# A change to a kernel

A Trainium2 kernel in raw Bass. Each change is traced through the code before it is run; then its result is given, and at the end why.

## The inputs

From the reference program:

~~~python
kernel_name = 'mk_flamingo_gated_d1_seqx_r2_70ffd4'
~~~

The reference program's inputs, by name, type and shape:

~~~text
x: float32 [2, 2048, 512]
ctx_1024: float32 [2, 128, 512]
g_xattn: float32 [1]
g_ffn: float32 [1]
L0_xattn_Wq: float32 [512, 512]
L0_xattn_Wk: float32 [512, 512]
L0_xattn_Wv: float32 [512, 512]
L0_xattn_Wo: float32 [512, 512]
L0_xattn_bq: float32 [512]
L0_xattn_bk: float32 [512]
L0_xattn_bv: float32 [512]
L0_xattn_bo: float32 [512]
L0_ffn_k0: bool [1024, 2048]
L0_ffn_k1: bool [2048, 2048]
L0_ffn_k2: bool [2048, 512]
L0_ffn_s0: float32 []
L0_ffn_s1: float32 []
L0_ffn_s2: float32 []
~~~

## The kernel

This version passes the check below. Parts that the changes do not touch are left out, as marked.

~~~python
from contextlib import ExitStack
import concourse.bass as bass
from concourse import mybir
P = 128
def gated_block_kernel(nc: bass.Bass, x, ctx, g_xattn, g_ffn, Wq, Wk, Wv, Wo, bq, bk, bv, bo,
                       k0, k1, k2, s0, s1, s2, out):
    f32, f16, f8, u8 = mybir.dt.float32, mybir.dt.float16, mybir.dt.float8e5, mybir.dt.uint8
    ALU = mybir.AluOpType
    ACT = mybir.ActivationFunctionType
    AX = mybir.AxisListType
    TOKENS, D = x.shape
    KEYS_ALL = ctx.shape[0]
    BATCHES = KEYS_ALL // P
    F = k1.shape[0]
    HEAD = 32
    HEADS = D // HEAD
    KT = D // P
    FT = F // P
    G = HEADS // 4
    CHUNK = 512
    TT = CHUNK // P
    CHUNKS = TOKENS // CHUNK
    PER_BATCH = CHUNKS // BATCHES
    U = G * TT
    VW = 2 * HEAD + 2
    EPS = 1e-5
    XS = 64.0
    WS = 256.0
    VS = 16.0
    PS = 1024.0
    W1S = 2.0 ** -11
    OUTS = 4.0 / (XS / 2 * W1S)
# ... lines 33 to 53 stand in the diff
        weave(FIRST_UNIT + 4 * u + 4, "PV", u)
# ... lines 55 to 64 stand in the diff
        FIRST_ITEMS += [("T1", t)] + ([("N1", t + 2)] if t + 2 < TT else [])
    FIRST_ITEMS += [("Q", 0), ("Q", 1)]
    for k in range(U + 2):
        FIRST_ITEMS += [("S", k)] if k < U else []
        FIRST_ITEMS += [("T", k - 1)] if 0 <= k - 1 < U else []
        FIRST_ITEMS += [("PV", k - 2)] if 0 <= k - 2 < U else []
        FIRST_ITEMS += [("Q", k // 4 + 1)] if k in (5, 9) else []
# ... lines 72 to 76 left out
    ON_PE = ("T1", "Q", "S", "T", "PV", "CT", "WO", "T2")
    LOOP_BANK = {item: 6 + n % 2 for n, item in enumerate(i for i in LOOP_ITEMS if i[0] in ON_PE)}
    KIND_BANKS = {"T1": (6, 7), "Q": (0, 1), "S": (2, 3), "T": (6, 7), "PV": (4, 5),
                  "CT": (0, 1), "WO": (2, 3), "T2": (6, 7)}
    FIRST_BANK = {item: KIND_BANKS[item[0]][item[1] % 2] for item in FIRST_ITEMS if item[0] in ON_PE}
    def user_before(items, bank, item):
        before = [i for i in items[:items.index(item)] if bank.get(i) == bank[item]]
        return before[-1] if before else None
    es = ExitStack()
    with es:
        def sb(name, shape, dt):
            return es.enter_context(nc.sbuf_tensor(name, shape, dt))
        def sem(name):
            return es.enter_context(nc.semaphore(name))
# ... lines 91 to 93 left out
        Wq_hi, Wq_lo = sb("Wq_hi", [P, KT, D], f16), sb("Wq_lo", [P, KT, D], f16)
        Wo_hi, Wo_lo = sb("Wo_hi", [P, KT, D], f16), sb("Wo_lo", [P, KT, D], f16)
        Kst = sb("Kst", [P, HEADS, BATCHES, P], f16)
        V = sb("V", [P, BATCHES, HEADS, VW], f16)
        ident = sb("ident", [P, P], f32)
        scal = sb("scal", [P, 5], f32)
        c = sb("c", [P, 16], f32)
# ... lines 101 to 109 stand in the diff
        hT_hi, hT_lo = hT[:, 0], hT[:, 1]
        Qf = sb("Qf", [P, CHUNK], f32)
        Qhl = sb("Qhl", [P, 2, 2, CHUNK], f16)
        Qst = sb("Qst", [P, 2, 4, CHUNK], f16)
        Pf = sb("Pf", [P, 2, 4 * P], f32)
        PT_hi, PT_lo = sb("PT_hi", [P, 2, 4 * P], f16), sb("PT_lo", [P, 2, 4 * P], f16)
        pvs = sb("pvs", [P, 2, 4, 2 * HEAD], f32)
# ... lines 117 to 120 left out
        h1_hi, h1_lo = sb("h1_hi", [P, 2, CHUNK], f16), sb("h1_lo", [P, 2, CHUNK], f16)
        stats = sb("stats", [P, TT, 6], f32)
        mv = sb("mv", [P, TT, 2], f32)
        rstd = sb("rstd", [P, TT], f32)
        var_eps = sb("var_eps", [P, TT], f32)
        minus_one = sb("minus_one", [P, 1], f32)
        halves = sb("halves", [P, 2, TT], f32)
        nmax = sb("nmax", [P, 2, 4], f32)
        rden = sb("rden", [P, 2, 4], f32)
# ... lines 130 to 136 stand in the diff
        k2_u = hT[:, :, :, :].rearrange("p a k n -> p (a k n)").bitcast(u8).rearrange(
            "p (k n) -> p k n", k=FT)
# ... lines 139 to 150 stand in the diff
        const_tanh, const_step = sem("const_tanh"), sem("const_step")
# ... lines 152 to 157 stand in the diff
        x_loaded, r_copied, out_stored = sem("x_loaded"), sem("r_copied"), sem("out_stored")
        var_ready, mv_ready, rstd_ready = sem("var_ready"), sem("mv_ready"), sem("rstd_ready")
        ln_step, xn_ready, xn_turned, xt_hi, xt_lo = (sem(n) for n in (
            "ln_step", "xn_ready", "xn_turned", "xt_hi", "xt_lo"))
        q_done, q_split, q_lo = sem("q_done"), sem("q_split"), sem("q_lo")
        q_stacked = [sem("q_stacked0"), sem("q_stacked1")]
        s_done, s_max, p_ready, p_turned, pt_hi, pt_lo = (sem(n) for n in (
            "s_done", "s_max", "p_ready", "p_turned", "pt_hi", "pt_lo"))
        pv_done, recip_done, pv_scaled, attn_ready = (sem(n) for n in (
            "pv_done", "recip_done", "pv_scaled", "attn_ready"))
        c_turned, ct_hi, ct_lo, wo_done, xb_ready, x1_ready = (sem(n) for n in (
            "c_turned", "ct_hi", "ct_lo", "wo_done", "xb_ready", "x1_ready"))
        ffn_done, ffn_hi, ffn_lo, l2_done, out_ready = (sem(n) for n in (
            "ffn_done", "ffn_hi", "ffn_lo", "l2_done", "out_ready"))
        NX, NU, NT, NG, NF, NLN, NR = 2 * TT, U, TT, G, 2 * FT, 2 * TT, 1 + TT
        STACKS = 16 * 16
        STACK_USES = G // 2
        def nth(chunk, per_chunk, n):
            return chunk * per_chunk + (n + 1)
        tanh_x, tanh_f, _, fin_part, sgn0, sgn1, h_scale, w1_a, w1_b, fin, wo_scale, abs0, abs1 = (
            c[:, n:n + 1] for n in range(13))
        def wait_apart(engine, semaphore, value):
            engine.wait_ge(semaphore, value)
            engine.nop(nofuse=True)
# ... lines 182 to 213 stand in the diff
                                     Qhl[32 * j:32 * j + 32, g % 2, r % 2, :])\
                          .then_inc(q_stacked[g % 2], 16)
            def keep_x1(a):
# ... lines 217 to 250 stand in the diff
            pool.memset(V[:, :, :, :], 1.0).then_inc(v_ones, 1)
            pool.wait_ge(ident_zero, 1)
            pool.affine_select(out=ident[:, :], in_=ident[:, :], compare_op=ALU.not_equal, fill=1.0,
                               base=0, pattern=[[-1, P]], channel_multiplier=1).then_inc(ident_made, 1)
            def attend(item, a, first):
                kind, n = item
                if kind in ("LN", "WO"):
                    r, w = (0, slice(0, TT)) if kind == "LN" else (1 + n, slice(n, n + 1))
                    pool.wait_ge(mv_ready, nth(a, NR, r))
                    pool.tensor_tensor(var_eps[:, w], mv[:, w, 1], halves[:, 1, w], ALU.add)\
                        .then_inc(var_ready, 1)
# ... lines 262 to 270 stand in the diff
                    pool.tensor_tensor(
                        attn[:, t, g * P:(g + 1) * P].rearrange("p (j d) -> p j d", j=4),
# ... lines 273 to 279 stand in the diff
                attend(item, 1, False)
            for _, f0, f1 in LOOPS:
                with pool.Fori(f0, f1) as i:
                    for item in LOOP_ITEMS:
# ... lines 284 to 308 stand in the diff
                    bank = (FIRST_BANK if first else LOOP_BANK)[item]
                    dst = xT_hi if kind == "T1" else hT_hi
                    act.wait_ge(xn_turned, nth(a, NX, k))
                    nc.scalar.activation(dst[:, :, n * P:(n + 1) * P],
                                         banks[bank][:, :].rearrange("p (k n) -> p k n", k=KT),
                                         ACT.Copy, scale=XS if kind == "T1" else h_scale)\
                        .then_inc(xt_hi, 1)
# ... lines 316 to 323 stand in the diff
                        act.wait_ge(q_lo, nth(a, NG, n - 1))
                    nc.scalar.activation(Qf[:, :], bank[:, :], ACT.Identity, bias=bq_c[:, n:n + 1],
                                         scale=1 / (XS * WS)).then_inc(q_split, 1)
                if kind == "S":
                    bank = banks[(FIRST_BANK if first else LOOP_BANK)[item]]
                    act.wait_ge(s_max, nth(a, NU, n))
                    for j in range(4):
                        last = nc.scalar.activation(
                            Pf[:, n % 2, j * P:(j + 1) * P], bank[:, j * P:(j + 1) * P], ACT.Exp,
                            bias=nmax[:, n % 2, j:j + 1], scale=1.0)
                    last.then_inc(p_ready, 1)
                if kind == "T":
                    bank = banks[(FIRST_BANK if first else LOOP_BANK)[item]]
                    act.wait_ge(p_turned, nth(a, NU, n))
                    nc.scalar.activation(PT_hi[:, n % 2, :], bank[:, :], ACT.Copy, scale=PS)\
                        .then_inc(pt_hi, 1)
                if kind == "CT":
                    bank = banks[(FIRST_BANK if first else LOOP_BANK)[item]]
                    act.wait_ge(c_turned, nth(a, NT, n))
                    nc.scalar.activation(cT_hi[:, n % 2, :], bank[:, :], ACT.Copy).then_inc(ct_hi, 1)
            def feed(slot, f):
                kind, n, q = slot
                if kind == "L0" or (kind == "L1" and q == 3):
                    e = n + (FT if kind == "L1" else 0)
                    dst = h0_hi[:, n, :] if kind == "L0" else h1_hi[:, n % 2, :]
# ... lines 349 to 372 stand in the diff
            for s, slot in enumerate(SLOTS):
                if slot[0] == "L0" and slot[1] % 2 == 0:
                    k = slot[1] // 2
                    nc.scalar.activation(W1[:, k, :], k1_u[:, k, :], ACT.Identity, bias=w1_b,
                                         scale=w1_a, saturate=False).then_inc(w1_made[0], 1)
# ... lines 378 to 424 stand in the diff
            def normalise(a, k, src, t, first):
                if not (first and k < 2):
                    dve.wait_ge(xn_turned, nth(a, NX, k - 2))
                V_.tensor_scalar(xn[:, k % 2, :], src, mv[:, t, 0:1], rstd[:, t:t + 1],
                                 ALU.subtract, ALU.mult).then_inc(xn_ready, 1)
            def attend(item, a, first):
                kind, n = item
                bank = banks[(FIRST_BANK if first else LOOP_BANK)[item]] if kind in ON_PE else None
# ... lines 433 to 439 stand in the diff
                    last.then_inc(mv_ready, 1)
# ... lines 441 to 447 stand in the diff
                    dve.wait_ge(xt_hi, nth(a, NX, k))
                    V_.scalar_tensor_tensor(
                        out=lo[:, :, n * P:(n + 1) * P],
                        in0=bank[:, :].rearrange("p (k n) -> p k n", k=KT),
                        scalar=XS if kind == "T1" else h_scale, in1=hi[:, :, n * P:(n + 1) * P],
                        op0=ALU.mult, op1=ALU.subtract).then_inc(xt_lo, 1)
                if kind == "Q":
                    dve.wait_ge(q_split, nth(a, NG, n))
                    V_.tensor_tensor(Qhl[:, n % 2, 1, :], Qf[:, :], Qhl[:, n % 2, 0, :], ALU.subtract)\
                        .then_inc(q_lo, 1)
                if kind == "S":
                    dve.wait_ge(s_done, nth(a, NU, n))
                    V_.tensor_reduce(nmax[:, n % 2, :], bank[:, :].rearrange("p (j k) -> p j k", j=4),
                                     AX.X, ALU.max, negate=True).then_inc(s_max, 1)
                if kind == "T":
                    dve.wait_ge(pt_hi, nth(a, NU, n))
# ... lines 464 to 466 left out
                if kind == "PV":
                    v = bank[:, :].rearrange("p (j n) -> p j n", j=4)
                    dve.wait_ge(pv_done, nth(a, NU, n))
# ... lines 470 to 481 left out
                if kind == "WO":
                    dve.wait_ge(wo_done, nth(a, NT, n))
                    dve.wait_ge(xb_ready, nth(a, NT, n))
# ... lines 485 to 487 left out
                    dve.wait_ge(x1_ready, nth(a, NT, n))
                    V_.bn_stats(stats[:, n, :], X[:, n, :]).then_inc(ln_step, 1)
                    wait_apart(dve, ln_step, nth(a, NLN, TT + n))
                    V_.bn_aggr(mv[:, n, :], stats[:, n, :]).then_inc(mv_ready, 1)
# ... lines 492 to 494 left out
            def feed(slot, f):
                kind, n, q = slot
                if kind == "L0" or (kind == "L1" and q == 3):
                    e = n + (FT if kind == "L1" else 0)
                    hi, lo = (h0_hi[:, n, :], h0_lo[:, n, :]) if kind == "L0" else (
                        h1_hi[:, n % 2, :], h1_lo[:, n % 2, :])
                    dve.wait_ge(ffn_hi, nth(f, NF, e))
                    V_.scalar_tensor_tensor(out=lo, in0=banks[e % 2][:, :], scalar=0.0, in1=hi,
                                            op0=ALU.max, op1=ALU.subtract).then_inc(ffn_lo, 1)
                if kind == "L2" and n == FT - 1:
# ... lines 505 to 511 stand in the diff
                if item == ("Q", 0):
                    dve.wait_ge(w_hi, 1)
                    V_.scalar_tensor_tensor(out=Wq_lo[:, :, :].rearrange("p k n -> p (k n)"),
# ... lines 515 to 531 stand in the diff
                                            in1=Wo_hi[:, :, :].rearrange("p k n -> p (k n)"),
                                            op0=ALU.mult, op1=ALU.subtract).then_inc(w_lo, 1)
                if item == ("S", 4):
                    dve.wait_ge(k0_in, 32)
                if item[0] == "S" and item[1] in (4, 7, 10, 13):
                    make_w0(item[1] // 3 - 1)
# ... lines 538 to 540 left out
            dve.wait_ge(k1_in, 16)
            for s, slot in enumerate(SLOTS):
                if slot[0] == "L0" and slot[1] % 2 == 0:
# ... lines 544 to 546 left out
                    dve.wait_ge(w1_made[1], slot[1] // 2 + 1)
# ... lines 548 to 559 left out
        def _(pe):
            mm, turn = nc.tensor.matmul, nc.tensor.transpose
            pe.wait_ge(ident_made, 1)
            pe.wait_ge(ctx_in, 16)
            for b in range(BATCHES):
                for k in range(KT):
                    last = turn(banks[6 + b][:, k * P:(k + 1) * P], ctx_f[:, b, k * P:(k + 1) * P],
                                ident[:, :])
                last.then_inc(ctx_turned, 1)
            pe.wait_ge(ctx_taken, BATCHES)
            pe.wait_ge(wk_in, 16)
            for m in range(KT):
                for k in range(KT):
# ... lines 573 to 584 stand in the diff
                        "S": (p_ready, NU, n), "T": (pt_lo, NU, n), "PV": (pv_scaled, NU, n),
                        "CT": (ct_lo, NT, n), "WO": (x1_ready, NT, n)}[kind]
            def attend(item, a, batch, first):
                kind, n = item
                if kind not in ON_PE:
                    return
                if first:
                    bank, before, since = FIRST_BANK[item], user_before(FIRST_ITEMS, FIRST_BANK, item), a
                else:
                    bank, before, since = LOOP_BANK[item], user_before(LOOP_ITEMS, LOOP_BANK, item), a
# ... lines 595 to 599 left out
                bank = banks[bank]
                if kind in ("T1", "T2"):
                    k = n + (TT if kind == "T2" else 0)
                    pe.wait_ge(xn_ready, nth(a, NX, k))
                    for d in range(KT):
                        last = turn(bank[:, d * P:(d + 1) * P], xn[:, k % 2, d * P:(d + 1) * P],
                                    ident[:, :])
                    last.then_inc(xn_turned, 1)
                if kind == "Q":
                    if n == 0:
                        pe.wait_ge(xt_lo, nth(a, NX, TT - 1))
                    for k in range(KT):
                        w_h, w_l = (w[:, k, n * P:(n + 1) * P] for w in (Wq_hi, Wq_lo))
                        mm(bank[:, :], w_h, xT_hi[:, k, :], start=k == 0, stop=False)
                        mm(bank[:, :], w_h, xT_lo[:, k, :], start=False, stop=False)
                        last = mm(bank[:, :], w_l, xT_hi[:, k, :], start=False, stop=k == KT - 1)
# ... lines 616 to 623 stand in the diff
                    last.then_inc(s_done, 1)
                if kind == "T":
                    pe.wait_ge(p_ready, nth(a, NU, n))
                    for j in range(4):
                        last = turn(bank[:, j * P:(j + 1) * P], Pf[:, n % 2, j * P:(j + 1) * P],
                                    ident[:, :])
                    last.then_inc(p_turned, 1)
                if kind == "PV":
                    g, t = divmod(n, TT)
                    pe.wait_ge(pt_lo, nth(a, NU, n))
                    for j in range(4):
                        o, v = bank[:, j * P:j * P + VW - 1], V[:, batch, 4 * g + j, 0:VW - 1]
                        mm(o, PT_hi[:, n % 2, j * P:(j + 1) * P], v, start=True, stop=False)
                        last = mm(o, PT_lo[:, n % 2, j * P:(j + 1) * P], v, start=False, stop=True)
                    last.then_inc(pv_done, 1)
                if kind == "CT":
                    pe.wait_ge(attn_ready, nth(a, NU, (G - 1) * TT + n))
                    for k in range(KT):
                        last = turn(bank[:, k * P:(k + 1) * P], attn[:, n, k * P:(k + 1) * P],
                                    ident[:, :])
                    last.then_inc(c_turned, 1)
                if kind == "WO":
                    pe.wait_ge(ct_lo, nth(a, NT, n))
# ... lines 647 to 652 left out
            def feed(slot, f):
                kind, n, q = slot
                if kind == "L0":
# ... lines 656 to 659 left out
                    for k in range(KT):
                        w = W0[:, k, n * P:(n + 1) * P]
                        mm(banks[n % 2][:, :], w, hT_hi[:, k, :], start=k == 0, stop=False)
                        last = mm(banks[n % 2][:, :], w, hT_lo[:, k, :], start=False, stop=k == KT - 1)
                    last.then_inc(ffn_done, 1)
                if kind == "L1":
                    if q == 0:
                        wait_apart(pe, ffn_lo, nth(f, NF, FT + n - 2))
                    if n == 0:
                        wait_apart(pe, ffn_lo, nth(f, NF, 4 * q + 3))
                    for k in range(4 * q, 4 * q + 4):
                        w = W1[:, k, n * P:(n + 1) * P]
                        mm(banks[n % 2][:, :], w, h0_hi[:, k, :], start=k == 0, stop=False)
                        last = mm(banks[n % 2][:, :], w, h0_lo[:, k, :], start=False, stop=k == FT - 1)
                    if q == 3:
                        last.then_inc(ffn_done, 1)
                if kind == "L2":
                    wait_apart(pe, ffn_lo, nth(f, NF, FT + n))
                    for t in range(TT):
                        tok = slice(t * P, (t + 1) * P)
                        mm(banks[2 + t][:, :], h1_hi[:, n % 2, tok], W2[:, n, :],
                           start=n == 0, stop=False)
                        last = mm(banks[2 + t][:, :], h1_lo[:, n % 2, tok], W2[:, n, :],
                                  start=False, stop=n == FT - 1)
                        if n == FT - 1:
                            last.then_inc(l2_done, 1)
            for item in FIRST_ITEMS:
# ... lines 687 to 699 stand in the diff
                if slot[:2] == ("L1", 0):
                    pe.wait_ge(w1_made[slot[2] // 2], 4 * (slot[2] % 2) + 4)
                feed(slot, 0)
                for item in WEAVE.get(s, ()):
                    attend(item, 1, 0, False)
            for batch, f0, f1 in LOOPS:
# ... lines 706 to 739 left out
~~~

## The check

Each version is built for the chip and then run in the instruction-level simulator with its race detector on. The run must end, and the outputs must be finite and agree with the reference within bounds. A version can fail by a data race, a semaphore race, a deadlock, NaN or inf, wrong values, a read of memory that it has not written, or a refusal by the build. The simulator fills memory that was never written with NaN and refuses most reads of bytes that still belong to an earlier tile.

## Change 1, to the kernel above

~~~diff
--- before.py
+++ after.py
@@ -33,21 +33,21 @@
     SCALE = HEAD ** -0.5
     SLOTS = [("L0", n, 0) for n in range(FT)]
     for n in range(FT):
-        SLOTS += [("L1", n, 0), ("L1", n, 1)] + ([("L2", n - 1, 0)] if n else [])
+        SLOTS += [("L1", n, 0), ("L1", n, 1)] + ([("L2", n - 1, 0)] if 0 < n < FT - 1 else [])
         SLOTS += [("L1", n, 2), ("L1", n, 3)]
-    SLOTS += [("L2", FT - 1, 0)]
+    SLOTS += [("L2", FT - 2, 0), ("L2", FT - 1, 0)]
     WEAVE = {}
     def weave(slot, *item):
         WEAVE.setdefault(slot, []).append(item)
-    FIRST_UNIT = 18
-    weave(7, "LN", 0)
-    weave(7, "N1", 0)
-    weave(7, "N1", 1)
+    FIRST_UNIT = 15
+    weave(1, "LN", 0)
+    weave(2, "N1", 0)
+    weave(2, "N1", 1)
     for t in range(TT):
-        weave(8 + t, "T1", t)
+        weave(4 + t, "T1", t)
         if t + 2 < TT:
-            weave(8 + t, "N1", t + 2)
-    for g, slot in enumerate((13, 15, 35, 51)):
+            weave(4 + t, "N1", t + 2)
+    for g, slot in enumerate((9, 11, FIRST_UNIT + 17, FIRST_UNIT + 33)):
         weave(slot, "Q", g)
     for u in range(U):
         weave(FIRST_UNIT + 4 * u + 2, "T", u)
@@ -55,10 +55,10 @@
     for u in range(U):
         weave(FIRST_UNIT + 4 * u, "S", u)
     for t in range(TT):
-        weave(73 + 4 * t, "CT", t)
-        weave(75 + 4 * t, "WO", t)
-        weave(76 + 4 * t, "N2", t)
-        weave(79 + 4 * t, "T2", t)
+        weave(FIRST_UNIT + 55 + 4 * t, "CT", t)
+        weave(FIRST_UNIT + 57 + 4 * t, "WO", t)
+        weave(FIRST_UNIT + 58 + 4 * t, "N2", t)
+        weave(FIRST_UNIT + 61 + 4 * t, "T2", t)
     LOOP_ITEMS = [item for slot in sorted(WEAVE) for item in WEAVE[slot]]
     FIRST_ITEMS = [("LN", 0), ("N1", 0), ("N1", 1)]
     for t in range(TT):
@@ -101,9 +101,9 @@
         bq_c, bk_c = sb("bq_c", [P, KT], f32), sb("bk_c", [P, KT], f32)
         bv_b = sb("bv_b", [P, D], f32)
         bo_b = sb("bo_b", [P, D], f32)
-        X = sb("X", [P, TT, D], f32)
-        RO = sb("RO", [P, 2, TT, D], f32)
-        R, O = RO[:, 0], RO[:, 1]
+        Y = sb("Y", [P, TT, D], f32)
+        XR = sb("XR", [P, 2, TT, D], f32)
+        X, R = XR[:, 0], XR[:, 1]
         xn = sb("xn", [P, 2, D], f32)
         xT_hi, xT_lo = sb("xT_hi", [P, KT, CHUNK], f16), sb("xT_lo", [P, KT, CHUNK], f16)
         hT = sb("hT", [P, 2, KT, CHUNK], f16)
@@ -130,7 +130,7 @@
         w1f = W1[:, :, :].rearrange("p k n -> p (k n)").bitcast(f32)
         fw = [w1f[:, w * KT * D:(w + 1) * KT * D].rearrange("p (k n) -> p k n", k=KT) for w in range(4)]
         Wk_f, Wv_f, Wq_f, Wo_f = fw
-        k0_u = RO[:, :, :, :].rearrange("p a t d -> p (a t d)").bitcast(u8).rearrange(
+        k0_u = XR[:, :, :, :].rearrange("p a t d -> p (a t d)").bitcast(u8).rearrange(
             "p (a k n) -> p a k n", a=2, k=KT)
         k1_u = H0[:, :, :, :].rearrange("p a k n -> p (a k n)").bitcast(u8).rearrange(
             "p (k n) -> p k n", k=FT)
@@ -139,12 +139,13 @@
         attn_f = attn[:, :, :].rearrange("p t d -> p (t d)")
         ctx_f = attn_f[:, 0:BATCHES * D].rearrange("p (b d) -> p b d", b=BATCHES)
         ctxT = attn_f[:, BATCHES * D:2 * BATCHES * D].rearrange("p (k n) -> p k n", k=KT)
-        Kf = Pf[:, 0, 0:BATCHES * P]
+        Kf = [Pf[:, n, 0:BATCHES * P] for n in range(2)]
         KHL = sb("KHL", [P, 2, KT, BATCHES * P], f16)
-        Vf = Qf
+        Vf = [pvs[:, :, :, :].rearrange("p a j n -> p (a j n)"),
+              h1_hi[:, :, :].rearrange("p a n -> p (a n)").bitcast(f32)]
         banks = [es.enter_context(nc.psum_tensor(f"bank{n}", [P, 512], f32)) for n in range(8)]
-        small_in, ctx_in, wk_in, wv_in, wq_in, wo_in = (sem(n) for n in (
-            "small_in", "ctx_in", "wk_in", "wv_in", "wq_in", "wo_in"))
+        scalars_in, bq_in, bk_in, bv_in, bo_in, ctx_in, wk_in, wv_in, wq_in, wo_in = (sem(n) for n in (
+            "scalars_in", "bq_in", "bk_in", "bv_in", "bo_in", "ctx_in", "wk_in", "wv_in", "wq_in", "wo_in"))
         k0_in, k1_in, k2_in = sem("k0_in"), sem("k1_in"), sem("k2_in")
         ident_made, ident_zero, v_ones, half_made, one_made = (
             sem(n) for n in ("ident_made", "ident_zero", "v_ones", "half_made", "one_made"))
@@ -152,6 +153,7 @@
         ctx_turned, ctx_taken = sem("ctx_turned"), sem("ctx_taken")
         k_done, k_float, k_hi, k_lo, k_stacked = (sem(n) for n in (
             "k_done", "k_float", "k_hi", "k_lo", "k_stacked"))
+        k_zero, k_spread = sem("k_zero"), sem("k_spread")
         v_done, v_float, v_hi, v_lo = (sem(n) for n in ("v_done", "v_float", "v_hi", "v_lo"))
         w_hi, w_lo = sem("w_hi"), sem("w_lo")
         w0_made, w2_made, w1_made = sem("w0_made"), sem("w2_made"), [sem("w1_made0"), sem("w1_made1")]
@@ -182,32 +184,44 @@
         block = es.enter_context(nc.Block())
         x_v = x.rearrange("(c p t) d -> c p (t d)", p=P, t=TT)
         out_v = out.rearrange("(c p t) d -> c p (t d)", p=P, t=TT)
-        X_flat = X[:, :, :].rearrange("p t d -> p (t d)")
+        Y_flat = Y[:, :, :].rearrange("p t d -> p (t d)")
+        X_flat = X.rearrange("p t d -> p (t d)")
         R_flat = R.rearrange("p t d -> p (t d)")
-        O_flat = O.rearrange("p t d -> p (t d)")
         @block.sync
         def _(sp):
-            sp.dma_start(ctx_f, ctx.rearrange("(b p) d -> p b d", p=P)).then_inc(ctx_in, 16)
-            sp.dma_start(Wk_f, Wk.rearrange("(k p) n -> p k n", p=P)).then_inc(wk_in, 16)
-            sp.dma_start(X_flat, x_v[0]).then_inc(x_loaded, 16)
-            sp.dma_start(Wq_f, Wq.rearrange("(k p) n -> p k n", p=P)).then_inc(wq_in, 16)
-            sp.dma_start(Wv_f, Wv.rearrange("(k p) n -> p k n", p=P)).then_inc(wv_in, 16)
-            sp.dma_start(Wo_f, Wo.rearrange("(k p) n -> p k n", p=P)).then_inc(wo_in, 16)
-            sp.dma_start(k2_u.bitcast(mybir.dt.uint32), k2.rearrange("(k p) n -> p k n", p=P)).then_inc(k2_in, 16)
+            def load(to, source, semaphore):
+                sp.dma_start(to, source).then_inc(semaphore, 16)
+            def by_rows(w):
+                return w.rearrange("(k p) n -> p k n", p=P)
+            def to_all(v, n):
+                return v.rearrange("(a n) -> a n", a=1).to_broadcast([P, n])
+            load(ctx_f, ctx.rearrange("(b p) d -> p b d", p=P), ctx_in)
+            load(Wk_f, by_rows(Wk), wk_in)
+            with nc.allow_non_contiguous_dma(reason="two biases of 2 KiB, one feature per row"):
+                load(bk_c[:, :], bk.rearrange("(k p) -> p k", p=P), bk_in)
+                load(Y_flat, x_v[0], x_loaded)
+                load(Wq_f, by_rows(Wq), wq_in)
+                load(bq_c[:, :], bq.rearrange("(k p) -> p k", p=P), bq_in)
+            load(Wv_f, by_rows(Wv), wv_in)
+            load(bv_b[:, :], to_all(bv, D), bv_in)
+            for n, s in enumerate((g_xattn, g_ffn, s0, s1, s2)):
+                load(scal[:, n:n + 1], to_all(s, 1), scalars_in)
+            load(bo_b[:, :], to_all(bo, D), bo_in)
+            load(Wo_f, by_rows(Wo), wo_in)
             for half in range(2):
-                sp.dma_start(k0_u[:, half].bitcast(mybir.dt.uint32), k0.rearrange("(a k p) n -> a p k n", a=2, p=P)[half])\
-                  .then_inc(k0_in, 16)
-            sp.dma_start(k1_u.bitcast(mybir.dt.uint32), k1.rearrange("(k p) n -> p k n", p=P)).then_inc(k1_in, 16)
-            sp.wait_ge(k_lo, KT)
+                load(k0_u[:, half].bitcast(mybir.dt.uint32),
+                     k0.rearrange("(a k p) n -> a p k n", a=2, p=P)[half], k0_in)
+            load(k2_u.bitcast(mybir.dt.uint32), by_rows(k2), k2_in)
+            load(k1_u.bitcast(mybir.dt.uint32), by_rows(k1), k1_in)
+            sp.wait_ge(s_done, NU)
             for r in range(4):
                 for j in range(4):
                     sp.dma_start(
                         Kst[32 * r:32 * r + 32, j::4, :, :].rearrange("p m b n -> p m (b n)"),
                         KHL[32 * j:32 * j + 32, r // 2, :, :]).then_inc(k_stacked, 16)
-            def stack_queries(a, g, first):
+            def stack_queries(a, g):
                 wait_apart(sp, q_lo, nth(a, NG, g))
-                if not (first and g < 2):
-                    wait_apart(sp, s_done, nth(a, NU, 4 * (g - 2) + 3))
+                wait_apart(sp, s_done, nth(a, NU, 4 * (g - 2) + 3))
                 for r in range(4):
                     for j in range(4):
                         sp.dma_start(Qst[32 * r:32 * r + 32, g % 2, j, :],
@@ -217,34 +231,38 @@
                 wait_apart(sp, x1_ready, nth(a, NT, NT - 1))
                 sp.dma_start(R_flat, X_flat).then_inc(r_copied, 16)
             def load_next(a):
-                wait_apart(sp, r_copied, nth(a, 16, 15))
-                wait_apart(sp, xn_ready, nth(a, NX, NX - 1))
-                sp.dma_start(X_flat, x_v[a + 1]).then_inc(x_loaded, 16)
+                wait_apart(sp, xb_ready, nth(a, NT, NT - 1))
+                sp.dma_start(Y_flat, x_v[a + 1]).then_inc(x_loaded, 16)
             def store(f):
                 wait_apart(sp, out_ready, nth(f, NT, NT - 1))
-                sp.dma_start(out_v[f], O_flat).then_inc(out_stored, 16)
+                sp.dma_start(out_v[f], R_flat).then_inc(out_stored, 16)
+                wait_apart(sp, out_stored, nth(f, 16, 15))
+            load_next(0)
+            keep_x1(0)
             for g in range(G):
-                stack_queries(0, g, True)
-            sp.wait_ge(w0_made, KT)
-            keep_x1(0)
-            load_next(0)
-            with sp.Fori(0, CHUNKS - 2) as i:
+                stack_queries(1, g)
+            load_next(1)
+            with sp.Fori(1, CHUNKS - 2) as i:
+                store(i - 1)
+                keep_x1(i)
                 for g in range(G):
-                    stack_queries(i + 1, g, False)
-                store(i)
-                keep_x1(i + 1)
+                    stack_queries(i + 1, g)
                 load_next(i + 1)
-                wait_apart(sp, out_stored, nth(i, 16, 15))
+            store(CHUNKS - 3)
+            keep_x1(CHUNKS - 2)
             for g in range(G):
-                stack_queries(CHUNKS - 1, g, False)
+                stack_queries(CHUNKS - 1, g)
             store(CHUNKS - 2)
             keep_x1(CHUNKS - 1)
-            sp.wait_ge(out_stored, nth(CHUNKS - 2, 16, 15))
-            store(CHUNKS - 1)
-            sp.wait_ge(out_stored, nth(CHUNKS - 1, 16, 15))
+            for t in range(TT):
+                sp.wait_ge(out_ready, nth(CHUNKS - 1, NT, t))
+                sp.dma_start(out.rearrange("(c p t) d -> c p t d", p=P, t=TT)[CHUNKS - 1, :, t],
+                             R[:, t, :]).then_inc(out_stored, 16)
+            sp.wait_ge(out_stored, (CHUNKS - 1 + TT) * 16)
         @block.gpsimd
         def _(pool):
             pool.memset(ident[:, :], 0.0).then_inc(ident_zero, 1)
+            pool.memset(Kst[:, :, :, :], 0.0).then_inc(k_zero, 1)
             pool.memset(minus_one[:, :], -1.0).then_inc(one_made, 1)
             pool.memset(halves[:, 0, :], -0.5).then_inc(half_made, 1)
             pool.memset(halves[:, 1, :], EPS).then_inc(half_made, 1)
@@ -262,9 +280,16 @@
                     pool.wait_ge(var_ready, nth(a, NR, r))
                     pool.tensor_tensor(rstd[:, w], var_eps[:, w], halves[:, 0, w], ALU.pow)\
                         .then_inc(rstd_ready, 1)
-                if kind == "N1":
-                    pool.wait_ge(xn_ready, nth(a, NX, n))
-                    pool.tensor_tensor(X[:, n, :], X[:, n, :], bo_b[:, :], ALU.add).then_inc(xb_ready, 1)
+                if kind == "CT":
+                    if n == 0 and first:
+                        pool.wait_ge(w0_made, KT)
+                        pool.wait_ge(const_step, 5)
+                    if n == 0 and not first:
+                        pool.wait_ge(r_copied, nth(a - 1, 16, 15))
+                        pool.wait_ge(xn_ready, nth(a - 1, NX, NX - 1))
+                    if n == 0:
+                        pool.wait_ge(x_loaded, nth(a, 16, 15))
+                    pool.tensor_tensor(X[:, n, :], Y[:, n, :], bo_b[:, :], ALU.add).then_inc(xb_ready, 1)
                 if kind == "PV":
                     g, t = divmod(n, TT)
                     pool.wait_ge(pv_scaled, nth(a, NU, n))
@@ -273,7 +298,6 @@
                         pvs[:, n % 2, :, 0:HEAD], pvs[:, n % 2, :, HEAD:2 * HEAD], ALU.add)\
                         .then_inc(attn_ready, 1)
             pool.wait_ge(half_made, 2)
-            pool.wait_ge(const_step, 5)
             for item in FIRST_ITEMS:
                 attend(item, 0, True)
             for item in LOOP_ITEMS:
@@ -284,25 +308,12 @@
                         attend(item, i + 1, False)
         @block.scalar
         def _(act):
-            for n, s in enumerate((g_xattn, g_ffn, s0, s1, s2)):
-                act.dma_start(scal[:, n:n + 1], s.rearrange("(a n) -> a n", a=1).to_broadcast([P, 1]))\
-                   .then_inc(small_in, 16)
-            with nc.allow_non_contiguous_dma(reason="two biases of 2 KiB, one feature per row"):
-                act.dma_start(bq_c[:, :], bq.rearrange("(k p) -> p k", p=P)).then_inc(small_in, 16)
-                act.dma_start(bk_c[:, :], bk.rearrange("(k p) -> p k", p=P)).then_inc(small_in, 16)
-            act.dma_start(bv_b[:, :], bv.rearrange("(a n) -> a n", a=1).to_broadcast([P, D]))\
-               .then_inc(small_in, 16)
-            act.dma_start(bo_b[:, :], bo.rearrange("(a n) -> a n", a=1).to_broadcast([P, D]))\
-               .then_inc(small_in, 16)
-            act.wait_ge(small_in, 9 * 16)
-            act.wait_ge(one_made, 1)
-            nc.scalar.activation(c[:, 0:2], scal[:, 0:2], ACT.Tanh).then_inc(const_tanh, 1)
             for m in range(KT):
                 act.wait_ge(k_float, m + 1)
-                nc.scalar.activation(KHL[:, 0, m, :], Kf, ACT.Copy).then_inc(k_hi, 1)
+                nc.scalar.activation(KHL[:, 0, m, :], Kf[m % 2], ACT.Copy).then_inc(k_hi, 1)
             act.wait_ge(wq_in, 16)
             nc.scalar.activation(Wq_hi[:, :, :], Wq_f, ACT.Copy, scale=WS).then_inc(w_hi, 1)
-            def attend(item, a, first):
+            def attend(item, a, first=False, second=False):
                 kind, n = item
                 if kind in ("T1", "T2"):
                     k = n + (TT if kind == "T2" else 0)
@@ -316,8 +327,14 @@
                 if kind == "Q":
                     bank = banks[(FIRST_BANK if first else LOOP_BANK)[item]]
                     act.wait_ge(q_done, nth(a, NG, n))
-                    if not (first and n < 2):
-                        act.wait_ge(q_stacked[n % 2], (a * STACK_USES + n // 2) * STACKS)
+                    if first and n == 0:
+                        act.wait_ge(bq_in, 16)
+                    if first and n >= 2:
+                        act.wait_ge(s_done, 4 * (n - 2) + 4)
+                    if second and n < 2:
+                        act.wait_ge(s_done, 4 * (n + 2) + 4)
+                    if not first and not (second and n < 2):
+                        act.wait_ge(q_stacked[n % 2], ((a - 1) * STACK_USES + n // 2) * STACKS)
                     nc.scalar.activation(Qhl[:, n % 2, 0, :], bank[:, :], ACT.Identity,
                                          bias=bq_c[:, n:n + 1], scale=1 / (XS * WS))
                     if not (first and n == 0):
@@ -349,24 +366,29 @@
                     act.wait_ge(ffn_done, nth(f, NF, e))
                     nc.scalar.activation(dst, banks[e % 2][:, :], ACT.Relu).then_inc(ffn_hi, 1)
             for item in FIRST_ITEMS:
-                if item == ("Q", 0):
+                if item == ("Q", 1):
                     for b in range(BATCHES):
                         act.wait_ge(v_float, b + 1)
                         act.wait_ge(v_ones, 1)
                         nc.scalar.activation(V[:, b, :, 0:HEAD],
-                                             Vf[:, :].rearrange("p (h d) -> p h d", h=HEADS),
+                                             Vf[b].rearrange("p (h d) -> p h d", h=HEADS),
                                              ACT.Copy, scale=VS).then_inc(v_hi, 1)
+                if item == ("S", 1):
+                    act.wait_ge(scalars_in, 5 * 16)
+                    nc.scalar.activation(c[:, 0:2], scal[:, 0:2], ACT.Tanh).then_inc(const_tanh, 1)
+                if item == ("S", 3):
                     act.wait_ge(wo_in, 16)
                     nc.scalar.activation(Wo_hi[:, :, :], Wo_f, ACT.Copy, scale=WS).then_inc(w_hi, 1)
-                    act.wait_ge(v_lo, BATCHES)
-                if item[0] == "PV" and item[1] < 4:
-                    q = slice(4 * item[1], 4 * item[1] + 4)
-                    act.wait_ge(k2_in, 16)
+                if item[0] == "PV" and item[1] % 4 == 3:
+                    q = slice(item[1] - 3, item[1] + 1)
+                    if item[1] == 3:
+                        act.wait_ge(k2_in, 16)
+                        act.wait_ge(one_made, 1)
                     nc.scalar.activation(W2[:, q, :], k2_u[:, q, :], ACT.Identity, bias=minus_one[:, :],
                                          scale=2.0, saturate=False).then_inc(w2_made, 1)
                 if item == ("T2", 0):
                     act.wait_ge(w2_made, 4)
-                attend(item, 0, True)
+                attend(item, 0, first=True)
             act.wait_ge(k1_in, 16)
             act.wait_ge(w_lo, 2)
             act.wait_ge(v_done, BATCHES)
@@ -378,47 +400,56 @@
                     act.wait_ge(w1_made[0], k + 1)
                 feed(slot, 0)
                 for item in WEAVE.get(s, ()):
-                    attend(item, 1, False)
+                    attend(item, 1, second=True)
             for _, f0, f1 in LOOPS:
                 with act.Fori(f0, f1) as i:
                     for s, slot in enumerate(SLOTS):
                         feed(slot, i)
                         for item in WEAVE.get(s, ()):
-                            attend(item, i + 1, False)
+                            attend(item, i + 1)
             for slot in SLOTS:
                 feed(slot, CHUNKS - 1)
         @block.vector
         def _(dve):
             V_ = nc.vector
-            dve.wait_ge(small_in, 9 * 16)
-            V_.tensor_scalar(c[:, 2:4], scal[:, 2:4], 0.0, None, ALU.is_ge).then_inc(const_step, 1)
-            dve.wait_ge(const_step, 1)
-            V_.tensor_scalar(c[:, 4:6], c[:, 2:4], 2.0, -1.0, ALU.mult, ALU.add).then_inc(const_step, 1)
-            dve.wait_ge(const_step, 2)
-            dve.wait_ge(const_tanh, 1)
-            V_.tensor_scalar(h_scale, sgn0, XS, None, ALU.mult)
-            V_.tensor_scalar(w1_a, sgn1, 2 * W1S, None, ALU.mult)
-            V_.tensor_scalar(w1_b, sgn1, -W1S, None, ALU.mult)
-            V_.tensor_scalar(wo_scale, tanh_x, 1 / (VS * WS), None, ALU.mult)
-            V_.tensor_scalar(fin_part, tanh_f, scal[:, 4:5], OUTS, ALU.mult, ALU.mult)
-            V_.tensor_tensor(c[:, 11:13], scal[:, 2:4], c[:, 4:6], ALU.mult).then_inc(const_step, 1)
-            dve.wait_ge(const_step, 3)
-            V_.tensor_scalar(fin, fin_part, abs0, abs1, ALU.mult, ALU.mult)\
-                .then_inc(const_step, 1)
-            V_.tensor_scalar(bo_b[:, :], bo_b[:, :], tanh_x, None, ALU.mult).then_inc(const_step, 1)
             for b in range(BATCHES):
                 dve.wait_ge(ctx_turned, b + 1)
                 V_.tensor_copy(ctxT[:, :, b * P:(b + 1) * P],
                                banks[6 + b][:, :].rearrange("p (k n) -> p k n", k=KT))\
                     .then_inc(ctx_taken, 1)
+            dve.wait_ge(bk_in, 16)
             for m in range(KT):
                 dve.wait_ge(k_done, m + 1)
-                if m:
-                    dve.wait_ge(k_lo, m)
-                V_.tensor_scalar(Kf, banks[m][:, 0:BATCHES * P], bk_c[:, m:m + 1], SCALE,
+                if m >= 2:
+                    dve.wait_ge(k_lo, m - 1)
+                V_.tensor_scalar(Kf[m % 2], banks[m][:, 0:BATCHES * P], bk_c[:, m:m + 1], SCALE,
                                  ALU.add, ALU.mult).then_inc(k_float, 1)
                 dve.wait_ge(k_hi, m + 1)
-                V_.tensor_tensor(KHL[:, 1, m, :], Kf, KHL[:, 0, m, :], ALU.subtract).then_inc(k_lo, 1)
+                V_.tensor_tensor(KHL[:, 1, m, :], Kf[m % 2], KHL[:, 0, m, :], ALU.subtract).then_inc(k_lo, 1)
+            dve.wait_ge(k_zero, 1)
+            dve.wait_ge(k_lo, KT)
+            for j in range(4):
+                rows = slice(HEAD * j, HEAD * j + HEAD)
+                V_.tensor_copy(Kst[rows, j::4, :, :], KHL[rows, :, :, 0:P].rearrange("p a m n -> p m a n"))\
+                    .then_inc(k_spread, 1)
+            def follow_scalars():
+                dve.wait_ge(scalars_in, 5 * 16)
+                V_.tensor_scalar(c[:, 2:4], scal[:, 2:4], 0.0, None, ALU.is_ge).then_inc(const_step, 1)
+                dve.wait_ge(const_step, 1)
+                V_.tensor_scalar(c[:, 4:6], c[:, 2:4], 2.0, -1.0, ALU.mult, ALU.add).then_inc(const_step, 1)
+                dve.wait_ge(const_step, 2)
+                dve.wait_ge(const_tanh, 1)
+                V_.tensor_scalar(h_scale, sgn0, XS, None, ALU.mult)
+                V_.tensor_scalar(w1_a, sgn1, 2 * W1S, None, ALU.mult)
+                V_.tensor_scalar(w1_b, sgn1, -W1S, None, ALU.mult)
+                V_.tensor_scalar(wo_scale, tanh_x, 1 / (VS * WS), None, ALU.mult)
+                V_.tensor_scalar(fin_part, tanh_f, scal[:, 4:5], OUTS, ALU.mult, ALU.mult)
+                V_.tensor_tensor(c[:, 11:13], scal[:, 2:4], c[:, 4:6], ALU.mult).then_inc(const_step, 1)
+                dve.wait_ge(const_step, 3)
+                V_.tensor_scalar(fin, fin_part, abs0, abs1, ALU.mult, ALU.mult)\
+                    .then_inc(const_step, 1)
+                dve.wait_ge(bo_in, 16)
+                V_.tensor_scalar(bo_b[:, :], bo_b[:, :], tanh_x, None, ALU.mult).then_inc(const_step, 1)
             def make_w0(k):
                 V_.tensor_tensor(W0[:, k, :], k0_u[:, 0, k, :], k0_u[:, 1, k, :], ALU.subtract,
                                  saturate=False).then_inc(w0_made, 1)
@@ -433,7 +464,7 @@
                 if kind == "LN":
                     dve.wait_ge(x_loaded, nth(a, 16, 15))
                     for t in range(TT):
-                        V_.bn_stats(stats[:, t, :], X[:, t, :]).then_inc(ln_step, 1)
+                        V_.bn_stats(stats[:, t, :], Y[:, t, :]).then_inc(ln_step, 1)
                     wait_apart(dve, ln_step, nth(a, NLN, TT - 1))
                     for t in range(TT):
                         last = V_.bn_aggr(mv[:, t, :], stats[:, t, :])
@@ -441,7 +472,7 @@
                 if kind == "N1":
                     if n == 0:
                         dve.wait_ge(rstd_ready, nth(a, NR, 0))
-                    normalise(a, n, X[:, n, :], n, first)
+                    normalise(a, n, Y[:, n, :], n, first)
                 if kind in ("T1", "T2"):
                     k = n + (TT if kind == "T2" else 0)
                     hi, lo = (xT_hi, xT_lo) if kind == "T1" else (hT_hi, hT_lo)
@@ -505,7 +536,7 @@
                     dve.wait_ge(r_copied, nth(f, 16, 15))
                     for t in range(TT):
                         dve.wait_ge(l2_done, nth(f, NT, t))
-                        V_.scalar_tensor_tensor(out=O[:, t, :], in0=banks[2 + t][:, :], scalar=fin,
+                        V_.scalar_tensor_tensor(out=R[:, t, :], in0=banks[2 + t][:, :], scalar=fin,
                                                 in1=R[:, t, :], op0=ALU.mult, op1=ALU.add)\
                             .then_inc(out_ready, 1)
             for item in FIRST_ITEMS:
@@ -515,17 +546,19 @@
                                             in0=Wq_f.rearrange("p k n -> p (k n)"), scalar=WS,
                                             in1=Wq_hi[:, :, :].rearrange("p k n -> p (k n)"),
                                             op0=ALU.mult, op1=ALU.subtract).then_inc(w_lo, 1)
+                if item == ("Q", 1):
+                    dve.wait_ge(bv_in, 16)
                     for b in range(BATCHES):
                         dve.wait_ge(v_done, b + 1)
-                        if b:
-                            dve.wait_ge(v_lo, b)
-                        V_.tensor_tensor(Vf[:, :], banks[4 + b][:, :], bv_b[:, :], ALU.add)\
+                        V_.tensor_tensor(Vf[b], banks[4 + b][:, :], bv_b[:, :], ALU.add)\
                             .then_inc(v_float, 1)
                         dve.wait_ge(v_hi, b + 1)
                         V_.scalar_tensor_tensor(
-                            out=V[:, b, :, HEAD:2 * HEAD], in0=Vf[:, :].rearrange("p (h d) -> p h d", h=HEADS),
+                            out=V[:, b, :, HEAD:2 * HEAD], in0=Vf[b].rearrange("p (h d) -> p h d", h=HEADS),
                             scalar=VS, in1=V[:, b, :, 0:HEAD], op0=ALU.mult, op1=ALU.subtract)\
                             .then_inc(v_lo, 1)
+                if item == ("S", 3):
+                    follow_scalars()
                     dve.wait_ge(w_hi, 2)
                     V_.scalar_tensor_tensor(out=Wo_lo[:, :, :].rearrange("p k n -> p (k n)"),
                                             in0=Wo_f.rearrange("p k n -> p (k n)"), scalar=WS,
@@ -573,12 +606,13 @@
                     last = mm(banks[m][:, 0:BATCHES * P], Wk_f[:, k, m * P:(m + 1) * P], ctxT[:, k, :],
                               start=k == 0, stop=k == KT - 1)
                 last.then_inc(k_done, 1)
-            pe.wait_ge(wv_in, 16)
-            for b in range(BATCHES):
-                for k in range(KT):
-                    last = mm(banks[4 + b][:, :], ctxT[:, k, b * P:(b + 1) * P], Wv_f[:, k, :],
-                              start=k == 0, stop=k == KT - 1)
-                last.then_inc(v_done, 1)
+            def make_values():
+                pe.wait_ge(wv_in, 16)
+                for b in range(BATCHES):
+                    for k in range(KT):
+                        last = mm(banks[4 + b][:, :], ctxT[:, k, b * P:(b + 1) * P], Wv_f[:, k, :],
+                                  start=k == 0, stop=k == KT - 1)
+                    last.then_inc(v_done, 1)
             def released(item, a):
                 kind, n = item
                 return {"T1": (xt_lo, NX, n), "T2": (xt_lo, NX, TT + n), "Q": (q_split, NG, n),
@@ -616,8 +650,17 @@
                     last.then_inc(q_done, 1)
                 if kind == "S":
                     g, t = divmod(n, TT)
+                    if first:
+                        if t == 0:
+                            pe.wait_ge(q_lo, g + 1)
+                        for part in range(4):
+                            last = mm(bank[:, :], Qhl[:, g % 2, part % 2, t * P:(t + 1) * P],
+                                      Kst[:, 4 * g:4 * g + 4, part // 2, :],
+                                      start=part == 0, stop=part == 3)
+                        last.then_inc(s_done, 1)
+                        return
                     if t == 0:
-                        pe.wait_ge(q_stacked[g % 2], (a * STACK_USES + g // 2 + 1) * STACKS)
+                        pe.wait_ge(q_stacked[g % 2], ((a - 1) * STACK_USES + g // 2 + 1) * STACKS)
                     for j in range(4):
                         last = mm(bank[:, j * P:(j + 1) * P], Qst[:, g % 2, j, t * P:(t + 1) * P],
                                   Kst[:, 4 * g + j, batch, :], start=True, stop=True)
@@ -687,13 +730,16 @@
                 if item == ("Q", 0):
                     pe.wait_ge(w_lo, 1)
                     pe.wait_ge(k_lo, KT)
+                if item == ("Q", 1):
+                    make_values()
                 if item == ("S", 0):
-                    pe.wait_ge(k_stacked, 16 * 16)
+                    pe.wait_ge(k_spread, 4)
                 if item == ("PV", 0):
                     pe.wait_ge(v_lo, BATCHES)
                 if item == ("WO", 0):
                     pe.wait_ge(w_lo, 2)
                 attend(item, 0, 0, True)
+            pe.wait_ge(k_stacked, 16 * 16)
             pe.wait_ge(w0_made, KT)
             pe.wait_ge(w2_made, 4)
             for s, slot in enumerate(SLOTS):
~~~

### Trace

1. Hunks in order.
- SLOTS and weave: `("L2", FT-2)` moves to the tail; FIRST_UNIT goes 18 to 15; LN/N1/T1/Q/CT/WO/N2/T2 slots move.
- Buffers: X becomes Y, RO becomes XR (X and R); O disappears; k0_u lies over XR.
- Kf becomes two halves of Pf; Vf becomes pvs and h1_hi viewed as f32.
- Semaphores: small_in splits into five; k_zero and k_spread are new.
- SP: all loads, the Kst stacking, stack_queries, load_next, store and the chunk loop.
- Pool: Kst memset; the bias add moves from N1 to CT.
- ACT: DMAs removed; Q waits, V, tanh, Wo_hi and W2 placement.
- DVE: Kst spread, follow_scalars, V at `("Q", 1)`, output in place in R.
- PE: make_values, first-chunk S through Qhl, k_stacked wait.

2. Slots, with FT=16, TT=4, G=4, U=16 (D=512, consistent with four W2 slices of four). L0 fills 0..15, L1 0 fills 16..19, n=1..14 take five slots each (20..89), L1 15 takes 90..93, then L2 14 at 94 and L2 15 at 95. Does h1 survive this? L2 14 reads `h1[:, 0]`; L1 15 writes `h1[:, 1]`, last read by L2 13, issued on PE in the n=14 block ahead of the matmuls whose ffn_done releases ACT. L2 still waits `nth(f, NF, FT + n)`. Closed.

3. Weave. S u is at 15+4u, T at 17+4u, PV at 19+4u. Q is at 9, 11, 32, 48. CT is at 70, 74, 78, 82, while PV 12..15 are at 67, 71, 75, 79, each ahead of the CT that needs it. T2 3 is at 88, inside 95. Q2 at 32 follows S 3 at 27; Q3 at 48 follows S 7 at 43. Everything keeps the old relative order, so the alternation of banks 6 and 7 is unaltered. N1 0 waits `nth(a, NX, -2)`, an earlier T2. Closed.

4. Space. Old X plus RO is three [TT, D] f32 blocks; Y plus XR is three. The other views alias existing tensors. No growth.

5. Does Y get overwritten while DVE still reads it? load_next waits `xb_ready` for CT 3. Pool reaches CT only after waiting on `pv_scaled`, which follows pv_done, Q, xt_lo of all T1 and so xn_ready of all N1. The bn_stats precede N1 on DVE. Pool's own Y reads carry xb_ready. Closed.

6. X. Pool writes X at CT. For chunk 0 X holds k0; `pool.wait_ge(w0_made, KT)` covers its readers, and make_w0 runs at S 4, 7, 10, 13, before CT. For later chunks, r_copied(a-1) covers the copy to R and xn_ready(a-1, 7) covers N2. DVE WO waits xb_ready. bo_b is ready by `const_step, 5`: three increments, then fin and bo_b, makes five. Closed.

7. R. store(i-1) waits out_ready, stores, then waits out_stored; keep_x1(i) follows and raises r_copied to 16(i+1). DVE waits that before its in-place elementwise write. R as k0 storage is free by keep_x1(0), since x1_ready follows CT and thus w0_made. Closed.

8. SP loop coverage. keep_x1: 0, then 1..CHUNKS-3, then CHUNKS-2, CHUNKS-1. Loads: x_v[1], x_v[2], then x_v[3..CHUNKS-1]. Stacks: 1, 2..CHUNKS-2, CHUNKS-1. Stores: 0..CHUNKS-4, CHUNKS-3, CHUNKS-2, then four pieces. The final wait is (CHUNKS-1+4)·16, the sum of all increments. Can it cycle? In pass i, CT of chunk i+1 (slot 70) needs r_copied(i), which needs store(i-1), finished by the preceding pass's output. load_next(i+1) needs CT 3 at slot 82, before store(i) at the end. Pass 0 likewise: load_next(0) and keep_x1(0) need only the first phase. No cycle.

9. Kst in the first phase. Pool zeroes it; DVE waits k_zero and k_lo. For rows 32j..32j+31, destination `Kst[rows, j::4, :, :]` is [32, 4, 2, 128], and the rearranged KHL slice is [32, 4, 2, 128] with hi/lo in the batch axis. BATCHES must be 2; the banks 6+b and the `part // 2` index agree with that. Head 4m+j then has only its own rows nonzero. S multiplies Qhl part%2 with Kst part//2 over 4·128=512 columns: hi·hi, lo·hi, hi·lo, lo·lo, the same four products as stacking. All operands are f16, and the output is one 2 KiB bank, with start on part 0 alone. The moving operand has two free dims against a flat output of equal count; the Trainium skill describes operands as start plus step/count pairs, so this is expressible. Values agree.

10. Does stacking overwrite Kst too early? SP waits `s_done, NU`, all 16 first-phase reads. KHL is complete there through k_spread, which DVE reached after k_lo 4. PE then waits k_stacked 256, exactly 16 DMAs of 16. The Trainium skill says only the full DMA increment means landed data; the full sum is used.

11. Qhl and Qst. First n=2 waits s_done 4, n=3 waits 8; chunk 1 n=0 waits 12, n=1 waits 16: each the last S reader of that half. Chunk 1 n=2 waits q_stacked[0] at 256, one stack. Chunk 2 n=0 waits 512, two. PE chunk 1 g=0 waits 256, g=2 512. DVE writes lo only after q_split, hence after the same wait. SP's s_done value for chunk 1 g=0 is 16-5+1=12, harmless because Qst has no earlier user; for chunk 2 g=0 it is 32-4=28, S 11 of chunk 1, right. Closed.

12. Prologue aliases. Kf halves: m=2 waits k_lo 1, and k_hi 1 was waited before that subtraction, so both readers are done. Vf[0] in pvs and Vf[1] in h1_hi are each 512 f32. PV 0 on PE waits v_lo 2 before anything writes pvs or h1. The dropped ACT wait on v_lo protected Qf, no longer an alias. ctxT sits in attn, read by make_values ahead of PV on PE. Banks 4 and 5 are used by PV only after v_lo. Q 0 waits `k_lo, KT` before reusing the K banks.

13. Does the prologue deadlock? At Q 1, PE makes v_done unaided; DVE raises v_float, ACT v_hi, DVE v_lo, twice. ACT has no v wait earlier, so Q 0 proceeds. At S 3 DVE needs const_tanh, issued by ACT at S 1, and w_hi 2, issued by ACT at the head of its S 3. Neither needs DVE's S 3. No cycle.

14. Moved inputs. bk_in is waited by DVE, bq_in by ACT at Q 0, bv_in by DVE, bo_in in follow_scalars, scalars at 80 on both readers. one_made is waited before W2. W2 slices at PV 3, 7, 11, 15 cover 0..15; w2_made 4 precedes T2 writing hT. h_scale reaches ACT's T2 through DVE's N2, xn_ready and PE. Closed.

15. Weighing. Lines left out include DVE's WO update and LOOPS, but no printed line conflicts with them. The riskiest new access is reuse of Kst, zeroed, spread, then overwritten; `sp.wait_ge(s_done, NU)` with `pe.wait_ge(k_stacked, 16 * 16)` closes it. The in-place R is closed by store's own out_stored wait. A residual risk is the builder's view of the two-dimensional moving operand. The forecast is a pass.

Verdict before the run: it passes the check (chance of passing: 86 in 100).

### Result

The version passed the check.

## Why change 1 passed

A near version failed with a data race:

~~~text
PsumBankConflict: PSUM bank conflict (core 0): PE WRITE(bank2) and the earlier PE WRITE(bank2) both use PSUM bank 2, partitions 0-31, and nothing orders them: the earlier instruction is PE instruction #76 and engine PE is only synchronized with PE instructions through #52. PSUM collision: two Tensor Engine matmuls from different row tiles (stationary operands at SBUF partitions 0 and 32, tiling mode 32x128) write the same PSUM bank quadrant (partitions 0-127 and 0-127) without ordering. The PE array runs different row tiles of one tiling mode concurrently; on trn2 this is NRT error 1004 (PSUM_COLLISION) at 4 or more fp32 columns per matmul and silently wrong sums at 1-2 columns.
[cut]
~~~

From that version to this one:

~~~diff
--- before.py
+++ after.py
@@ -154,4 +154,5 @@
         k_done, k_float, k_hi, k_lo, k_stacked = (sem(n) for n in (
             "k_done", "k_float", "k_hi", "k_lo", "k_stacked"))
+        k_zero, k_spread = sem("k_zero"), sem("k_spread")
         v_done, v_float, v_hi, v_lo = (sem(n) for n in ("v_done", "v_float", "v_hi", "v_lo"))
         w_hi, w_lo = sem("w_hi"), sem("w_lo")
@@ -213,5 +214,5 @@
             load(k2_u.bitcast(mybir.dt.uint32), by_rows(k2), k2_in)
             load(k1_u.bitcast(mybir.dt.uint32), by_rows(k1), k1_in)
-            sp.wait_ge(k_lo, KT)
+            sp.wait_ge(s_done, NU)
             for r in range(4):
                 for j in range(4):
@@ -262,4 +263,5 @@
         def _(pool):
             pool.memset(ident[:, :], 0.0).then_inc(ident_zero, 1)
+            pool.memset(Kst[:, :, :, :], 0.0).then_inc(k_zero, 1)
             pool.memset(minus_one[:, :], -1.0).then_inc(one_made, 1)
             pool.memset(halves[:, 0, :], -0.5).then_inc(half_made, 1)
@@ -425,4 +427,10 @@
                 dve.wait_ge(k_hi, m + 1)
                 V_.tensor_tensor(KHL[:, 1, m, :], Kf[m % 2], KHL[:, 0, m, :], ALU.subtract).then_inc(k_lo, 1)
+            dve.wait_ge(k_zero, 1)
+            dve.wait_ge(k_lo, KT)
+            for j in range(4):
+                rows = slice(HEAD * j, HEAD * j + HEAD)
+                V_.tensor_copy(Kst[rows, j::4, :, :], KHL[rows, :, :, 0:P].rearrange("p a m n -> p m a n"))\
+                    .then_inc(k_spread, 1)
             def follow_scalars():
                 dve.wait_ge(scalars_in, 5 * 16)
@@ -646,11 +654,8 @@
                         if t == 0:
                             pe.wait_ge(q_lo, g + 1)
-                        for j in range(4):
-                            rows = slice(HEAD * j, HEAD * j + HEAD)
-                            for part in range(4):
-                                last = mm(bank[:, j * P:(j + 1) * P],
-                                          Qhl[rows, g % 2, part % 2, t * P:(t + 1) * P],
-                                          KHL[rows, part // 2, g, 0:P], start=part == 0, stop=part == 3,
-                                          tile_position=(HEAD * j, 0))
+                        for part in range(4):
+                            last = mm(bank[:, :], Qhl[:, g % 2, part % 2, t * P:(t + 1) * P],
+                                      Kst[:, 4 * g:4 * g + 4, part // 2, :],
+                                      start=part == 0, stop=part == 3)
                         last.then_inc(s_done, 1)
                         return
@@ -728,4 +733,6 @@
                 if item == ("Q", 1):
                     make_values()
+                if item == ("S", 0):
+                    pe.wait_ge(k_spread, 4)
                 if item == ("PV", 0):
                     pe.wait_ge(v_lo, BATCHES)
~~~

The easiest place to break was the first chunk's scores, where one bank holds four heads of only 32 feature rows each. The kernel keeps a single row tile: `mm(bank[:, :], Qhl[:, g % 2, part % 2, t * P:(t + 1) * P],` takes all 128 partitions. The heads are kept apart by zeros: Pool clears `Kst`, and DVE copies head 4m+j into its own 32 rows only. The four parts accumulate in order, with `start=part == 0`.

The near version issued the heads separately with `tile_position=(HEAD * j, 0)`, all into one bank. Its message names stationary operands at partitions 0 and 32, both writing bank2 on partitions 0-127; these are likely the j=0 and j=1 matmuls of `("S", 0)`. Disjoint columns do not help. The rule is in the message and on the PSUM skill page, which agree: row tiles of one tiling mode must not write one bank quadrant unordered. The page gives error 1004 at 4 or more fp32 columns; these matmuls had 128. The near version on a chip: not run.

Borrowing `Kst` needs three orders: `dve.wait_ge(k_zero, 1)` before the copies, `pe.wait_ge(k_spread, 4)` before `("S", 0)`, and `sp.wait_ge(s_done, NU)` before stacking overwrites it.

The trace in hindsight. The forecast was right. Step 9 decided it, with step 10: full-height operands, zeros off each head's rows, one start per bank, and `Kst` not restacked before 16 scores are done. Step 9 justified the products but never stated that one row tile per bank is what prevents a PSUM collision, the fault the near version met. The doubt left open in step 15, whether the build accepts a moving operand with two free dimensions, is settled for the build by the pass. Step 8 matched SP's passes to the other engines' while `LOOPS` is left out; step 15 admits that and the unprinted WO lines.

To carry over. When matmuls of fewer than 128 rows share a PSUM bank, check whether their stationary operands start in different row tiles, even where their output columns are disjoint. Where zero padding to full height replaces them, check that the padding is written before the matmul and the buffer is not reused before its last read.
